# A change to a kernel

A Trainium2 kernel in Tile for eight cores. Each change is traced through the code before it is run; then its result is given, and at the end why.

## The inputs

From the reference program:

~~~python
kernel_name = 'mk_flamingo_gated_d1_seqx_r4_4d35fd'
~~~

The reference program's inputs, by name, type and shape, before any split over the cores:

~~~text
x: bfloat16 [16, 128, 512]
ctx_2048: bfloat16 [16, 128, 512]
g_xattn: bfloat16 [1]
g_ffn: bfloat16 [1]
L0_ffn_w_router: bfloat16 [512, 16]
L0_ffn_w_gate: bfloat16 [16, 512, 256]
L0_ffn_w_up: bfloat16 [16, 512, 256]
L0_ffn_w_down: bfloat16 [16, 256, 512]
L0_ffn_w_sh_gate: bfloat16 [512, 1408]
L0_ffn_w_sh_up: bfloat16 [512, 1408]
L0_ffn_w_sh_down: bfloat16 [1408, 512]
L0_ffn_w_sh_expert_gate: bfloat16 [512, 1]
~~~

## The kernel

This version passes the check below.

~~~python
import concourse.bass as bass
import concourse.tile as tile
from concourse import mybir
from concourse.libnrt import PhysicalAddress, get_dma_mask_from_physical, logical_to_physical_core_id
from concourse.masks import make_identity
BF = mybir.dt.bfloat16
F32 = mybir.dt.float32
I32 = mybir.dt.int32
ALU = mybir.AluOpType
ACT = mybir.ActivationFunctionType
GROUP = [list(range(8))]
NB, P, M = 2, 128, 512
E, F, SF = 16, 256, 1408
KT = 4
NSF = SF // 128
EPS = 1e-5
HM = 256
C = 96
SAFE = 64.0
T = NB * P
MAGIC = 0x5F3759DF - (2 << 23)
def input_shard_spec():
    ax = ("core_a", "core_b", "hbm")
    return {"x": (ax, None, None), "ctx_2048": (ax, None, None)}
def kernel(tc, ins, outs):
    nc = tc.nc
    out = outs[0]
    mult, add, sub = ALU.mult, ALU.add, ALU.subtract
    with (
        tc.sbuf_pool(name="wts", bufs=1) as wp,
        tc.sbuf_pool(name="cst", bufs=1) as cp,
        tc.sbuf_pool(name="work", bufs=2) as kp,
        tc.psum_pool(name="ps", bufs=1) as pp,
        tc.manual_schedule(engines={mybir.EngineType.PE}),
    ):
        cnt = [0]
        chk = [mybir.EngineType.PE, mybir.EngineType.DVE, mybir.EngineType.Activation]
        def bank(i, shape, dt=F32):
            cnt[0] += 1
            return pp.tile(shape, dt, name=f"bk{cnt[0]}", offset=2048 * i)
        x_sb = [cp.tile([P, M], BF, name=f"x{b}") for b in range(NB)]
        c_sb = [cp.tile([P, M], BF, name=f"c{b}") for b in range(NB)]
        gates = cp.tile([P, 2], BF, name="gates")
        wr = cp.tile([P, KT, 17], BF, name="wr")
        for b in range(NB):
            nc.sync.dma_start(out=x_sb[b][:], in_=ins["x"][b])
            nc.scalar.dma_start(out=c_sb[b][:], in_=ins["ctx_2048"][b])
        nc.sync.dma_start(out=gates[:, 0:1], in_=ins["g_xattn"].rearrange("(o k) -> o k", o=1).broadcast_to([P, 1]))
        nc.sync.dma_start(out=gates[:, 1:2], in_=ins["g_ffn"].rearrange("(o k) -> o k", o=1).broadcast_to([P, 1]))
        nc.sync.dma_start(out=wr[:, :, 0:16], in_=ins["L0_ffn_w_router"].rearrange("(k p) e -> p k e", p=P))
        nc.sync.dma_start(out=wr[:, :, 16:17], in_=ins["L0_ffn_w_sh_expert_gate"].rearrange("(k p) e -> p k e", p=P),
                          allow_slow_non_contiguous=True)
        wsgu = wp.tile([P, 2, KT, SF], BF, name="wsgu", tag="wsgu")
        wsd = wp.tile([P, NSF, M], BF, name="wsd", tag="wsd")
        nc.sync.dma_start(out=wsgu[:, 0], in_=ins["L0_ffn_w_sh_gate"].rearrange("(k p) f -> p k f", p=P))
        nc.sync.dma_start(out=wsgu[:, 1], in_=ins["L0_ffn_w_sh_up"].rearrange("(k p) f -> p k f", p=P))
        nc.sync.dma_start(out=wsd[:], in_=ins["L0_ffn_w_sh_down"].rearrange("(k p) f -> p k f", p=P))
        wg = wp.tile([P, E, KT, F], BF, name="wg")
        wu = wp.tile([P, E, KT, F], BF, name="wu")
        wd = wp.tile([P, E, 2, M], BF, name="wd")
        for e in range(E):
            nc.sync.dma_start(out=wg[:, e], in_=ins["L0_ffn_w_gate"][e].rearrange("(k p) f -> p k f", p=P))
            nc.sync.dma_start(out=wu[:, e], in_=ins["L0_ffn_w_up"][e].rearrange("(k p) f -> p k f", p=P))
            nc.sync.dma_start(out=wd[:, e], in_=ins["L0_ffn_w_down"][e].rearrange("(k p) f -> p k f", p=P))
        warm = cp.tile([P, 1], F32, name="warm")
        nc.vector.memset(warm[:], 0.0)
        nc.scalar.activation(warm[:], warm[:], ACT.Tanh)
        pidx = cp.tile([P, 1], I32, name="pidx")
        nc.gpsimd.iota(pidx[:], [[0, 1]], base=0, channel_multiplier=1)
        pbit = cp.tile([P, 1], I32, name="pbit")
        nc.vector.tensor_scalar(pbit[:], pidx[:], 16, None, op0=ALU.bitwise_and)
        mask = [cp.tile([P, 1], F32, name=f"mask{p}") for p in range(2)]
        nc.vector.tensor_scalar(mask[1][:], pbit[:], 1.0 / 16, None, op0=mult)
        lead = [nc.vector.tensor_scalar(mask[0][:], pbit[:], -1.0 / 16, 1.0, op0=mult, op1=add)]
        nhalf = cp.tile([P, 1], F32, name="nhalf")
        nc.gpsimd.memset(nhalf[:], -0.5)
        ones = [cp.tile([P, 32], BF, name=f"ones{p}") for p in range(2)]
        vt = [[cp.tile([P, KT, 4, 32], BF, name=f"vt{b}{p}") for p in range(2)] for b in range(NB)]
        ident = cp.tile([P, P], BF, name="ident")
        make_identity(nc, ident[:])
        for p in range(2):
            nc.gpsimd.memset(ones[p][:], 0.0)
            nc.gpsimd.memset(ones[p][:, 16 * p:16 * p + 16], 1.0)
        for p in range(2):
            nc.gpsimd.memset(vt[0][p][:], 0.0)
        tg = cp.tile([P, 2], F32, name="tg")
        tgh = cp.tile([P, 1], F32, name="tgh")
        def rsqrt(var, tag):
            ve = kp.tile([P, 1], F32, name="ve" + tag)
            nc.vector.tensor_scalar(ve[:], var, EPS, None, op0=add)
            rs = kp.tile([P, 1], F32, name="rs" + tag)
            nc.gpsimd.tensor_tensor(rs[:], ve[:], nhalf[:], op=ALU.pow)
            return rs
        q = [cp.tile([P, M], BF, name=f"q{b}") for b in range(NB)]
        km = [[cp.tile([P, M], BF, name=f"km{b}{p}") for p in range(2)] for b in range(NB)]
        q2 = [cp.tile([P, M], BF, name=f"q2{b}") for b in range(NB)]
        qs = [[q[b], q2[b]] for b in range(NB)]
        kone = [None]
        def behind(inst, other):
            tc.add_manual_dep(inst.ins, other.ins.name,
                              mybir.DependencyInfo(mybir.DependencyClass.NoSync, mybir.DependencyReason.DATA),
                              reason="order of the queue")
        def prep(b):
            st = kp.tile([P, 6], F32, name="sta")
            first = nc.vector.bn_stats(st[:], x_sb[b][:])
            behind(first, lead[0])
            mv = kp.tile([P, 2], F32, name="mva")
            nc.vector.bn_aggr(mv[:], st[:])
            rs = rsqrt(mv[:, 1:2], "a")
            k0 = nc.vector.tensor_scalar(km[b][0][:], c_sb[b][:], mask[0][:], None, op0=mult)
            lead[0] = nc.vector.tensor_scalar(q[b][:], x_sb[b][:], mv[:, 0:1], rs[:], op0=sub, op1=mult)
            if b == 0:
                behind(k0, first)
            k1 = nc.vector.tensor_scalar(km[b][1][:], c_sb[b][:], mask[1][:], None, op0=mult)
            behind(k1, lead[0])
            kone[0] = k1
            nc.gpsimd.tensor_copy(q2[b][:], q[b][:])
        def vprep(b):
            tp = bank(7, [P, KT, 4, 32], BF)
            for n in range(KT):
                nc.tensor.transpose(tp[:, n].rearrange("p a b -> p (a b)"), c_sb[b][:, n * P:(n + 1) * P], ident[:])
            for p in range(2):
                lead[0] = nc.vector.tensor_copy(vt[b][p][:, :, :, 16 * p:16 * p + 16], tp[:, :, :, 16 * p:16 * p + 16])
                behind(lead[0], kone[0])
        x1 = [cp.tile([P, M], F32, name=f"x1{b}") for b in range(NB)]
        xn = [cp.tile([P, M], BF, name=f"xn{b}") for b in range(NB)]
        xnT = cp.tile([P, KT, T], BF, name="xnT")
        st2 = [cp.tile([P, 2, 6], F32, name=f"st2{b}") for b in range(NB)]
        ok = cp.tile([1, 1], I32, name="ok")
        hblk = cp.tile([P, 8], BF, name="hblk")
        bq = cp.tile([P, NB, 2], F32, name="bq")
        def bounds(b):
            for j, t in enumerate((q[b], c_sb[b])):
                behind(nc.vector.tensor_reduce(bq[:, b, j:j + 1], t[:], axis=mybir.AxisListType.X, op=ALU.max,
                                               apply_absolute_value=True), kone[0])
        def decide(bk):
            pr = kp.tile([P, NB], BF, name="bpr")
            nc.vector.scalar_tensor_tensor(pr[:], bq[:, :, 0], 0.25, bq[:, :, 1], op0=mult, op1=mult)
            ps = bank(bk, [1, NB, 8])
            for b in range(NB):
                nc.tensor.matmul(ps[:, b], lhsT=pr[:, b:b + 1], rhs=hblk[:], start=True, stop=True)
            mx = kp.tile([1, 1], F32, name="bmx")
            nc.vector.tensor_reduce(mx[:], ps[:].rearrange("p a b -> p (a b)"), axis=mybir.AxisListType.X, op=ALU.max)
            nc.vector.tensor_scalar(ok[:], mx[:], SAFE, None, op0=ALU.is_le)
        def true_max():
            srow = [kp.tile([P, 1], F32, name=f"srow{p}", bufs=1) for p in range(2)]
            lowb = kp.tile([P, 1], I32, name="lowb", bufs=1)
            nc.vector.tensor_scalar(lowb[:], pidx[:], 15, None, op0=ALU.bitwise_and)
            for p in range(2):
                nc.vector.tensor_scalar(srow[p][:], lowb[:], 1.5, mask[1 - p][:], op0=ALU.is_le, op1=mult)
            for b in range(NB):
                nm = [xnT[:, :, p * P:(p + 1) * P] for p in range(2)]
                for p in range(2):
                    nc.vector.memset(nm[p], 0.0)
                    for g in range(4):
                        for mt in range(KT):
                            ps = bank(7, [P, M])
                            nc.tensor.matmul(ps[:], lhsT=q[b][32 * g:32 * g + 32, mt * P:(mt + 1) * P],
                                             rhs=km[b][p][32 * g:32 * g + 32, :], start=True, stop=True)
                            mx = kp.tile([P, 1], F32, name="tmx")
                            nc.vector.tensor_reduce(mx[:], ps[:], axis=mybir.AxisListType.X, op=ALU.max)
                            j = 32 * g + 16 * (1 - p)
                            nc.vector.tensor_scalar(nm[p][:, mt, j:j + 1], mx[:], -1.0, None, op0=mult)
                            nc.vector.scalar_tensor_tensor(nm[p][:, mt, j + 1:j + 2], mx[:], -1.0, nm[p][:, mt, j:j + 1],
                                                           op0=mult, op1=sub)
                for p in (1, 0):
                    tp = bank(7, [P, KT, P], BF)
                    for mt in range(KT):
                        nc.tensor.transpose(tp[:, mt], nm[p][:, mt, :], ident[:])
                    nc.vector.scalar_tensor_tensor(qs[b][p][:], q[b][:], mask[p][:], tp[:].rearrange("p a b -> p (a b)"),
                                                   op0=mult, op1=add)
                    nc.vector.tensor_scalar(km[b][p][:], km[b][p][:], srow[p][:], None, op0=add)
        pairs = [(b, h, p, n) for b in range(NB) for h in range(2) for p in range(2) for n in range(2)]
        sbank = [0]
        exps = []
        def emit_s(pr, into=None):
            b, h, p, npair = pr
            res = []
            for gp in range(2):
                ps = bank(2 * (sbank[0] % 3), [P, 2, M])
                sbank[0] += 1
                for n2 in range(2):
                    n = 2 * npair + n2
                    for j in range(2):
                        g = 2 * gp + j
                        nc.tensor.matmul(ps[:, j, n2 * HM:(n2 + 1) * HM],
                                         lhsT=km[b][p][32 * g:32 * g + 32, n * P:(n + 1) * P],
                                         rhs=qs[b][p][32 * g:32 * g + 32, h * HM:(h + 1) * HM], start=True, stop=True)
                if into is None:
                    pt = kp.tile([P, 2, M], BF, name="pt", tag="pt", bufs=4)[:]
                else:
                    pt = into[gp]
                exps.append(nc.scalar.activation(pt, ps[:], ACT.Exp, scale=0.25))
                res.append(pt)
            return res
        ab = {}
        def emit_pv(pr, pts, bk=6):
            b, h, p, npair = pr
            if p == 0 and npair == 0:
                ab[bk] = bank(bk, [P, 2, HM])
            for k in (1, 0):
                for gp in range(2):
                    for n2 in range(2):
                        n = 2 * npair + n2
                        for j in range(2):
                            g = 2 * gp + j
                            w = vt[b][p][:, n, g, :] if k == 0 else ones[p][:]
                            nc.tensor.matmul(ab[bk][32 * g:32 * g + 32, k, :], lhsT=w,
                                             rhs=pts[gp][:, j, n2 * HM:(n2 + 1) * HM],
                                             start=(k == 1 and p == 0 and n == 0), stop=(p == 1 and n == KT - 1),
                                             tile_position=(0, 32 * g), skip_group_check=True)
        def post_half(b, h, bk=6):
            last = b == NB - 1 and h == 1
            if last:
                o, sm = ab[bk][:, 0], ab[bk][:, 1]
            else:
                sb = kp.tile([P, 2, HM], F32, name="sb", bufs=1)
                nc.vector.tensor_copy(sb[:], ab[bk][:])
                o, sm = sb[:, 0], sb[:, 1]
            tt = kp.tile([P, HM], F32, name="tt", tag="tt", bufs=1)
            nc.vector.transpose(tt[:], sm)
            rc = kp.tile([P, 8, 2], F32, name="rc")
            nc.vector.reciprocal(rc[:], tt[:].rearrange("p (b s r) -> p b s r", b=8, s=2)[:, :, :, 0])
            r2 = kp.tile([P, 8, 2, 16], F32, name="r2", tag="r2", bufs=1)
            nc.vector.tensor_scalar(r2[:], rc[:].unsqueeze(3).broadcast_to([P, 8, 2, 16]), tg[:, 0:1], None, op0=mult)
            rr = kp.tile([P, HM], F32, name="rr", tag="tt", bufs=1)
            nc.vector.transpose(rr[:], r2[:].rearrange("p b s r -> p (b s r)"))
            on = kp.tile([P, HM], F32, name="on", tag="r2", bufs=1)
            nc.vector.tensor_tensor(on[:], o, rr[:], op=mult)
            cols = slice(h * HM, (h + 1) * HM)
            nc.vector.tensor_tensor(x1[b][:, cols], on[:], x_sb[b][:, cols], op=add)
            nc.vector.bn_stats(st2[b][:, h], x1[b][:, cols])
        def post_norm(b):
            mv = kp.tile([P, 2], F32, name="mvf")
            nc.vector.bn_aggr(mv[:], st2[b][:])
            rs = rsqrt(mv[:, 1:2], "f")
            nc.vector.tensor_scalar(xn[b][:], x1[b][:], mv[:, 0:1], rs[:], op0=sub, op1=mult)
        def post_tr(b, bk):
            tp = bank(bk, [P, KT, P], BF)
            for k in range(KT):
                nc.tensor.transpose(tp[:, k], xn[b][:, k * P:(k + 1) * P], ident[:])
            nc.vector.tensor_copy(xnT[:, :, b * P:(b + 1) * P], tp[:])
        comb = [cp.tile([P, E], BF, name=f"comb{b}") for b in range(NB)]
        msk = [cp.tile([P, E], BF, name=f"msk{b}") for b in range(NB)]
        pms = [cp.tile([P, E], BF, name=f"pm{b}") for b in range(NB)]
        fits = cp.tile([1, 1], I32, name="fits")
        G = [cp.tile([P, E, C], BF, name=f"G{b}") for b in range(NB)]
        GT = cp.tile([C, NB, E, P], BF, name="GT")
        wsl = cp.tile([C, E], F32, name="wsl")
        gate = [cp.tile([P, 1], F32, name=f"gt{b}") for b in range(NB)]
        def router(b, bk):
            lg = bank(bk, [P, 17])
            for k in range(KT):
                nc.tensor.matmul(lg[:], lhsT=xnT[:, k, b * P:(b + 1) * P], rhs=wr[:, k, :], start=k == 0, stop=k == KT - 1)
            ls = kp.tile([P, 17], F32, name="ls")
            nc.vector.tensor_copy(ls[:], lg[:])
            m8 = kp.tile([P, 8], F32, name="m8")
            nc.vector.max(m8[:], ls[:, 0:16])
            nc.vector.tensor_scalar(msk[b][:], ls[:, 0:16], m8[:, 3:4], None, op0=ALU.is_ge)
            nm = kp.tile([P, 1], F32, name="nm")
            nc.vector.tensor_scalar(nm[:], m8[:, 0:1], -1.0, None, op0=mult)
            ex = kp.tile([P, 16], F32, name="ex")
            nc.scalar.activation(ex[:], ls[:, 0:16], ACT.Exp, bias=nm[:])
            th = kp.tile([P, 1], F32, name="th")
            nc.scalar.activation(th[:], ls[:, 16:17], ACT.Tanh, scale=0.5)
            def weights():
                em = kp.tile([P, 16], F32, name="em")
                es = kp.tile([P, 1], F32, name="es")
                nc.vector.scalar_tensor_tensor(em[:], ls[:, 0:16], m8[:, 3:4], ex[:], op0=ALU.is_ge, op1=mult, accum_out=es[:])
                er = kp.tile([P, 1], F32, name="er")
                nc.vector.reciprocal(er[:], es[:])
                nc.vector.tensor_scalar(comb[b][:], em[:], er[:], tgh[:], op0=mult, op1=mult)
                g1 = kp.tile([P, 1], F32, name="g1")
                nc.vector.tensor_scalar(g1[:], th[:], 1.0, 0.5, op0=add, op1=mult)
                nc.vector.tensor_scalar(gate[b][:], g1[:], tgh[:], None, op0=mult)
            return weights
        def positions(b, bk):
            ps2 = bank(bk, [P, 2 * E])
            ps = ps2[:, 0:E]
            nc.tensor.matmul(ps, lhsT=ustr[:], rhs=msk[b][:], start=True, stop=b == 0)
            if b == 1:
                nc.tensor.matmul(ps, lhsT=uall[:], rhs=msk[0][:], start=False, stop=True)
                for b2 in range(NB):
                    nc.tensor.matmul(ps2[0:1, E:2 * E], lhsT=uall[:, 0:1], rhs=msk[b2][:], start=b2 == 0, stop=b2 == 1)
            pm = pms[b]
            nc.vector.scalar_tensor_tensor(pm[:], msk[b][:], -128.0, ps, op0=mult, op1=add)
            for e0 in (0, 8):
                nc.vector.tensor_tensor(G[b][:, e0:e0 + 8], pm[:, e0:e0 + 8].unsqueeze(2).broadcast_to([P, 8, C]),
                                        iot[:].unsqueeze(1).broadcast_to([P, 8, C]), op=ALU.is_equal)
            if b == 1:
                cm = kp.tile([1, 1], F32, name="cm")
                nc.vector.tensor_reduce(cm[:], ps2[0:1, E:2 * E], axis=mybir.AxisListType.X, op=ALU.max)
                nc.vector.tensor_scalar(fits[:], cm[:], float(C), None, op0=ALU.is_le)
        def gtrans(b, hf, bk):
            tp = bank(bk, [C, 8, P], BF)
            for e in range(8):
                nc.tensor.transpose(tp[:, e], G[b][:, 8 * hf + e, :], ident[:])
            nc.any.tensor_copy(GT[:, b, 8 * hf:8 * hf + 8, :], tp[:])
        def wslot(bk):
            ps = bank(bk, [C, E])
            for e in range(E):
                for b in range(NB):
                    nc.tensor.matmul(ps[:, e:e + 1], lhsT=G[b][:, e, :], rhs=comb[b][:, e:e + 1], start=b == 0, stop=b == 1)
            nc.vector.tensor_copy(wsl[:], ps[:])
        def gather(e):
            ps = bank(4 + e % 2, [P, KT, C])
            for k in range(KT):
                for b in range(NB):
                    nc.tensor.matmul(ps[:, k], lhsT=xn[b][:, k * P:(k + 1) * P], rhs=G[b][:, e, :], start=b == 0, stop=b == 1)
            xg = kp.tile([P, KT, C], BF, name="xg", bufs=3)
            nc.vector.tensor_copy(xg[:], ps[:])
            return xg
        def glu(act, gps, ups, shape, tag):
            th = kp.tile(shape, BF, name="th" + tag, tag="th" + tag)
            nc.scalar.activation(th[:], gps, ACT.Tanh, scale=0.5)
            sg = kp.tile(shape, BF, name="sg" + tag, tag="sg" + tag)
            nc.vector.scalar_tensor_tensor(sg[:], th[:], 1.0, gps, op0=add, op1=mult)
            nc.vector.tensor_tensor(act, sg[:], ups, op=mult)
        NU = (NSF + 1) // 2
        sacts = {}
        def sh_gu(u, b, bk):
            nf = min(2, NSF - 2 * u)
            gu = bank(bk, [P, 2, 2, P])
            for w in range(2):
                for f in range(nf):
                    i = 2 * u + f
                    for k in range(KT):
                        nc.tensor.matmul(gu[:, w, f], lhsT=wsgu[:, w, k, i * P:(i + 1) * P],
                                         rhs=xnT[:, k, b * P:(b + 1) * P], start=k == 0, stop=k == KT - 1)
            a = kp.tile([P, 2, P], BF, name="ash", tag="ash", bufs=7)
            glu(a[:, 0:nf], gu[:, 0, 0:nf], gu[:, 1, 0:nf], [P, nf, P], "s")
            sacts[u, b] = a
        def sh_down(u, b, acc):
            for f in range(min(2, NSF - 2 * u)):
                i = 2 * u + f
                nc.tensor.matmul(acc[:], lhsT=sacts[u, b][:, f], rhs=wsd[:, i, :], start=i == 0, stop=i == NSF - 1)
        def sh_add(b, acc):
            nc.vector.scalar_tensor_tensor(x1[b][:], acc[:], gate[b][:], x1[b][:], op0=mult, op1=add)
        ustr = cp.tile([P, P], BF, name="ustr")
        uall = cp.tile([P, P], BF, name="uall")
        iot = cp.tile([P, C], BF, name="iot")
        prep(0)
        pend = None
        wts0 = [None]
        okr = [None]
        def mid(i):
            if i == 1:
                prep(1)
                for p in range(2):
                    nc.gpsimd.memset(vt[1][p][:], 0.0)
                nc.gpsimd.memset(ustr[:], 1.0)
                nc.gpsimd.affine_select(out=ustr[:], in_=ustr[:], pattern=[[1, P]], compare_op=ALU.is_gt,
                                        fill=0.0, base=0, channel_multiplier=-1)
                nc.gpsimd.memset(uall[:], 1.0)
                nc.gpsimd.memset(hblk[:], 1.0)
                nc.gpsimd.affine_select(out=hblk[:], in_=hblk[:], pattern=[[-16, 8]], compare_op=ALU.is_ge,
                                        fill=0.0, base=0, channel_multiplier=1)
                nc.gpsimd.affine_select(out=hblk[:], in_=hblk[:], pattern=[[16, 8]], compare_op=ALU.is_ge,
                                        fill=0.0, base=15, channel_multiplier=-1)
                nc.gpsimd.iota(iot[:], [[1, C]], base=-128, channel_multiplier=0, allow_small_or_imprecise_dtypes=True)
                behind(nc.scalar.activation(tg[:], gates[:], ACT.Tanh), exps[0])
                nc.vector.tensor_scalar(tgh[:], tg[:, 1:2], 0.5, None, op0=mult)
            elif i == 2:
                bounds(0)
                bounds(1)
                vprep(1)
            elif i == 3:
                decide(7)
            elif i == 4:
                okr[0] = nc.values_load(ok[:], engines=chk, min_val=0, max_val=1,
                                        skip_runtime_bounds_check_because="a comparison result is 0 or 1")
                with tc.If(okr[0] == 0, preferred_fallthrough_block=False):
                    true_max()
            elif i == 6:
                with tc.If(okr[0] == 0, preferred_fallthrough_block=False):
                    redo(0)
            elif i == 8:
                with tc.If(okr[0] == 0, preferred_fallthrough_block=False):
                    redo(1)
                post_norm(0)
            elif i == 10:
                post_tr(0, 7)
            elif i == 11:
                wts0[0] = router(0, 7)
            elif i == 12:
                wts0[0]()
                sh_gu(0, 0, 7)
            elif i == 13:
                positions(0, 7)
            elif i == 14:
                sh_gu(1, 0, 7)
            elif i == 15:
                sh_gu(2, 0, 7)
        def redo(h):
            into = [G[j][:].rearrange("p e c -> p (e c)")[:, 0:2 * M].rearrange("p (a m) -> p a m", a=2) for j in range(2)]
            for pr in pairs[4 * h:4 * h + 4]:
                emit_pv(pr, emit_s(pr, into), 7)
            post_half(0, h, 7)
        for i, pr in enumerate(pairs):
            pts = emit_s(pr)
            if i == 0:
                vprep(0)
            else:
                emit_pv(*pend)
                if pend[0][2:] == (1, 1):
                    post_half(pend[0][0], pend[0][1])
            mid(i)
            pend = (pr, pts)
        emit_pv(*pend)
        post_half(1, 1)
        post_norm(1)
        sacc = [None, None]
        sacc[0] = bank(0, [P, M])
        sh_gu(3, 0, 2)
        sh_gu(4, 0, 3)
        sh_gu(5, 0, 4)
        for u in range(3):
            sh_down(u, 0, sacc[0])
        gtrans(0, 0, 5)
        for u in range(3, NU):
            sh_down(u, 0, sacc[0])
        post_tr(1, 7)
        wts1 = router(1, 5)
        sh_gu(0, 1, 2)
        wts1()
        gtrans(0, 1, 4)
        sh_gu(1, 1, 3)
        positions(1, 6)
        sh_add(0, sacc[0])
        sacc[1] = bank(1, [P, M])
        sh_gu(2, 1, 2)
        sh_down(0, 1, sacc[1])
        sh_gu(3, 1, 3)
        sh_down(1, 1, sacc[1])
        gtrans(1, 0, 7)
        sh_gu(4, 1, 2)
        sh_down(2, 1, sacc[1])
        gtrans(1, 1, 6)
        xgs = {0: gather(0)}
        sh_gu(5, 1, 3)
        sh_down(3, 1, sacc[1])
        wslot(7)
        xgs[1] = gather(1)
        def ex_gu(e, xg):
            gu = bank(2 + e % 2, [P, 2, 2, C])
            for w, W in ((0, wg), (1, wu)):
                for f in range(2):
                    for k in range(KT):
                        nc.tensor.matmul(gu[:, w, f], lhsT=W[:, e, k, f * P:(f + 1) * P], rhs=xg[:, k, :],
                                         start=k == 0, stop=k == KT - 1)
            a = kp.tile([P, 2, C], BF, name="aex", bufs=3)
            glu(a[:], gu[:, 0], gu[:, 1], [P, 2, C], "e")
            return a
        def ex_down(e, a):
            ps = bank(6 + e % 2, [C, M])
            for f in range(2):
                nc.tensor.matmul(ps[:], lhsT=a[:, f, :], rhs=wd[:, e, f, :], start=f == 0, stop=f == 1)
            if e % 2 == 0:
                ypair[0] = kp.tile([C, 2, M], BF, name="y", tag="pt" if e < 8 else "y", bufs=4)
            y = ypair[0][:, e % 2]
            nc.scalar.activation(y, ps[:], ACT.Copy, scale=wsl[:, e:e + 1])
            return y
        def spill():
            cr = [kp.tile([P, E], F32, name=f"cr{b}", bufs=1) for b in range(NB)]
            for b in range(NB):
                nc.vector.scalar_tensor_tensor(cr[b][:], pms[b][:], float(C - 128), comb[b][:], op0=ALU.is_ge, op1=mult)
            with tc.For_i(0, E) as e:
                one = bass.ds(e, 1)
                a = []
                for f in range(2):
                    gu = bank(2 + f, [P, 2, T])
                    for w, W in ((0, wg), (1, wu)):
                        for k in range(KT):
                            nc.tensor.matmul(gu[:, w], lhsT=W[:, one, k, f * P:(f + 1) * P].rearrange("p o f -> p (o f)"),
                                             rhs=xnT[:, k, :], start=k == 0, stop=k == KT - 1)
                    a.append(kp.tile([P, 2, P], BF, name="ash", tag="ash", bufs=7)[:].rearrange("p a b -> p (a b)"))
                    glu(a[f], gu[:, 0], gu[:, 1], [P, T], "s")
                for b in range(NB):
                    ps = bank(4 + b, [P, M])
                    for f in range(2):
                        nc.tensor.matmul(ps[:], lhsT=a[f][:, b * P:(b + 1) * P],
                                         rhs=wd[:, one, f, :].rearrange("p o f -> p (o f)"), start=f == 0, stop=f == 1)
                    nc.vector.scalar_tensor_tensor(x1[b][:], ps[:], cr[b][:, one], x1[b][:], op0=mult, op1=add)
        acts, ys, ypair = {}, {}, [None]
        acts[0] = ex_gu(0, xgs[0])
        sh_down(4, 1, sacc[1])
        sh_down(5, 1, sacc[1])
        sh_add(1, sacc[1])
        for e in range(E):
            if e + 2 < E:
                xgs[e + 2] = gather(e + 2)
            if e + 1 < E:
                acts[e + 1] = ex_gu(e + 1, xgs[e + 1])
            if e == E - 2:
                fitr = nc.values_load(fits[:], min_val=0, max_val=1,
                                         skip_runtime_bounds_check_because="a comparison result is 0 or 1")
            if e == E - 1:
                with tc.If(fitr == 0, preferred_fallthrough_block=False):
                    spill()
            ys[e] = ex_down(e, acts[e])
        NP = 4
        every = wp.tile([P, NP, 8, HM], BF, name="every", tag="wsgu")
        mine = wp.tile([P, NP, HM], BF, name="mine", tag="wsd")
        for i in range(NP):
            b, h = i // 2, i % 2
            acc = bank((0, 1, 2, 3)[i], [P, HM])
            for e in range(E):
                nc.tensor.matmul(acc[:], lhsT=GT[:, b, e, :], rhs=ys[e][:, h * HM:(h + 1) * HM], start=e == 0, stop=e == E - 1)
            nc.vector.tensor_tensor(mine[:, i], acc[:], x1[b][:, h * HM:(h + 1) * HM], op=add)
        ov = out.rearrange("(r b) p (h f) -> b h p r f", b=NB, h=2)
        with tc.collective(replica_groups=GROUP, shared_outs=[every[:]], sems=NP) as cc:
            for arm in tc.SwitchCoreId([mybir.EngineType.Pool, mybir.EngineType.SP]):
                me = arm.logical % 8
                base = arm.logical - me
                phys = [logical_to_physical_core_id(base + r, arm.node_id_4) for r in range(8)]
                if me == 0:
                    total = sum(bin(get_dma_mask_from_physical(phys[r], phys[0])).count("1") for r in range(1, 8))
                    cc.wait_entry_barrier(synchronizes=[])
                    for i in range(NP):
                        nc.sync.dma_start(out=ov[i // 2, i % 2, :, 0, :], in_=mine[:, i])
                        cc.wait_inc(cc.sems[i], total, acquire=[every[:, i]])
                        nc.sync.dma_start(out=ov[i // 2, i % 2, :, 1:8, :], in_=every[:, i, 1:8])
                else:
                    pa = PhysicalAddress.from_phys(phys[0], node_id=arm.node_id_4)
                    for i in range(NP):
                        cc.remote_dma(every[:, i, me], mine[:, i], remote_sem=cc.sems[i], pid=pa.pnc, routing_id=pa.rid,
                                      dma_engine_mask=get_dma_mask_from_physical(phys[me], phys[0]))
~~~

## The check

Each version is built for the chip and then run in the instruction-level simulator with its race detector on. The run must end, and the outputs must be finite and agree with the reference within bounds. A version can fail by a data race, a semaphore race, a deadlock, NaN or inf, wrong values, a read of memory that it has not written, or a refusal by the build. The simulator fills memory that was never written with NaN and refuses most reads of bytes that still belong to an earlier tile. Tile gives a tile its slot at its first write; tiles of one tag take their slots in the order in which the code first writes them, while other ready work may be reordered; a deadlock over slots is found when the kernel is built.

## Change 1, to the kernel above

~~~diff
--- before.py
+++ after.py
@@ -37,7 +37,7 @@
         chk = [mybir.EngineType.PE, mybir.EngineType.DVE, mybir.EngineType.Activation]
         def bank(i, shape, dt=F32):
             cnt[0] += 1
-            return pp.tile(shape, dt, name=f"bk{cnt[0]}", offset=2048 * i)
+            return pp.tile(shape, dt, name=f"bk{cnt[0]}", offset=int(2048 * i))
         x_sb = [cp.tile([P, M], BF, name=f"x{b}") for b in range(NB)]
         c_sb = [cp.tile([P, M], BF, name=f"c{b}") for b in range(NB)]
         gates = cp.tile([P, 2], BF, name="gates")
@@ -109,8 +109,7 @@
             rs = rsqrt(mv[:, 1:2], "a")
             k0 = nc.vector.tensor_scalar(km[b][0][:], c_sb[b][:], mask[0][:], None, op0=mult)
             lead[0] = nc.vector.tensor_scalar(q[b][:], x_sb[b][:], mv[:, 0:1], rs[:], op0=sub, op1=mult)
-            if b == 0:
-                behind(k0, first)
+            behind(k0, first if b == 0 else lead[0])
             k1 = nc.vector.tensor_scalar(km[b][1][:], c_sb[b][:], mask[1][:], None, op0=mult)
             behind(k1, lead[0])
             kone[0] = k1
@@ -316,24 +315,22 @@
             sg = kp.tile(shape, BF, name="sg" + tag, tag="sg" + tag)
             nc.vector.scalar_tensor_tensor(sg[:], th[:], 1.0, gps, op0=add, op1=mult)
             nc.vector.tensor_tensor(act, sg[:], ups, op=mult)
-        NU = (NSF + 1) // 2
         sacts = {}
-        def sh_gu(u, b, bk):
-            nf = min(2, NSF - 2 * u)
-            gu = bank(bk, [P, 2, 2, P])
+        def sh_gu(i0, nf, b, bk):
+            gu = bank(bk, [P, 2, nf, P])
             for w in range(2):
                 for f in range(nf):
-                    i = 2 * u + f
+                    i = i0 + f
                     for k in range(KT):
                         nc.tensor.matmul(gu[:, w, f], lhsT=wsgu[:, w, k, i * P:(i + 1) * P],
                                          rhs=xnT[:, k, b * P:(b + 1) * P], start=k == 0, stop=k == KT - 1)
-            a = kp.tile([P, 2, P], BF, name="ash", tag="ash", bufs=7)
-            glu(a[:, 0:nf], gu[:, 0, 0:nf], gu[:, 1, 0:nf], [P, nf, P], "s")
-            sacts[u, b] = a
-        def sh_down(u, b, acc):
-            for f in range(min(2, NSF - 2 * u)):
-                i = 2 * u + f
-                nc.tensor.matmul(acc[:], lhsT=sacts[u, b][:, f], rhs=wsd[:, i, :], start=i == 0, stop=i == NSF - 1)
+            a = kp.tile([P, nf, P], BF, name=f"ash{nf}", tag=f"ash{nf}", bufs=(7, 4)[nf - 1])
+            glu(a[:], gu[:, 0], gu[:, 1], [P, nf, P], f"s{nf}")
+            for f in range(nf):
+                sacts[i0 + f, b] = a[:, f]
+        def sh_down(i0, nf, b, acc):
+            for i in range(i0, i0 + nf):
+                nc.tensor.matmul(acc[:], lhsT=sacts[i, b], rhs=wsd[:, i, :], start=i == 0, stop=i == NSF - 1)
         def sh_add(b, acc):
             nc.vector.scalar_tensor_tensor(x1[b][:], acc[:], gate[b][:], x1[b][:], op0=mult, op1=add)
         ustr = cp.tile([P, P], BF, name="ustr")
@@ -359,7 +356,7 @@
                                         fill=0.0, base=15, channel_multiplier=-1)
                 nc.gpsimd.iota(iot[:], [[1, C]], base=-128, channel_multiplier=0, allow_small_or_imprecise_dtypes=True)
                 behind(nc.scalar.activation(tg[:], gates[:], ACT.Tanh), exps[0])
-                nc.vector.tensor_scalar(tgh[:], tg[:, 1:2], 0.5, None, op0=mult)
+                behind(nc.vector.tensor_scalar(tgh[:], tg[:, 1:2], 0.5, None, op0=mult), kone[0])
             elif i == 2:
                 bounds(0)
                 bounds(1)
@@ -378,19 +375,21 @@
                 with tc.If(okr[0] == 0, preferred_fallthrough_block=False):
                     redo(1)
                 post_norm(0)
-            elif i == 10:
+            elif i == 11:
                 post_tr(0, 7)
-            elif i == 11:
+            elif i == 12:
                 wts0[0] = router(0, 7)
-            elif i == 12:
+                sh_gu(0, 1, 0, 7.5)
+            elif i == 13:
                 wts0[0]()
-                sh_gu(0, 0, 7)
-            elif i == 13:
                 positions(0, 7)
+                sh_gu(1, 1, 0, 7.5)
             elif i == 14:
-                sh_gu(1, 0, 7)
+                sh_gu(2, 1, 0, 7)
+                sh_gu(3, 1, 0, 7.5)
             elif i == 15:
-                sh_gu(2, 0, 7)
+                sh_gu(4, 1, 0, 7)
+                sh_gu(5, 1, 0, 7.5)
         def redo(h):
             into = [G[j][:].rearrange("p e c -> p (e c)")[:, 0:2 * M].rearrange("p (a m) -> p a m", a=2) for j in range(2)]
             for pr in pairs[4 * h:4 * h + 4]:
@@ -411,34 +410,32 @@
         post_norm(1)
         sacc = [None, None]
         sacc[0] = bank(0, [P, M])
-        sh_gu(3, 0, 2)
-        sh_gu(4, 0, 3)
-        sh_gu(5, 0, 4)
-        for u in range(3):
-            sh_down(u, 0, sacc[0])
+        sh_gu(6, 2, 0, 2)
+        sh_gu(8, 2, 0, 3)
+        sh_gu(10, 1, 0, 4)
+        sh_down(0, 6, 0, sacc[0])
         gtrans(0, 0, 5)
-        for u in range(3, NU):
-            sh_down(u, 0, sacc[0])
+        sh_down(6, 5, 0, sacc[0])
         post_tr(1, 7)
         wts1 = router(1, 5)
-        sh_gu(0, 1, 2)
+        sh_gu(0, 2, 1, 2)
         wts1()
         gtrans(0, 1, 4)
-        sh_gu(1, 1, 3)
+        sh_gu(2, 2, 1, 3)
         positions(1, 6)
         sh_add(0, sacc[0])
         sacc[1] = bank(1, [P, M])
-        sh_gu(2, 1, 2)
-        sh_down(0, 1, sacc[1])
-        sh_gu(3, 1, 3)
-        sh_down(1, 1, sacc[1])
+        sh_gu(4, 2, 1, 2)
+        sh_down(0, 2, 1, sacc[1])
+        sh_gu(6, 2, 1, 3)
+        sh_down(2, 2, 1, sacc[1])
         gtrans(1, 0, 7)
-        sh_gu(4, 1, 2)
-        sh_down(2, 1, sacc[1])
+        sh_gu(8, 2, 1, 2)
+        sh_down(4, 2, 1, sacc[1])
         gtrans(1, 1, 6)
         xgs = {0: gather(0)}
-        sh_gu(5, 1, 3)
-        sh_down(3, 1, sacc[1])
+        sh_gu(10, 1, 1, 3)
+        sh_down(6, 2, 1, sacc[1])
         wslot(7)
         xgs[1] = gather(1)
         def ex_gu(e, xg):
@@ -473,8 +470,8 @@
                         for k in range(KT):
                             nc.tensor.matmul(gu[:, w], lhsT=W[:, one, k, f * P:(f + 1) * P].rearrange("p o f -> p (o f)"),
                                              rhs=xnT[:, k, :], start=k == 0, stop=k == KT - 1)
-                    a.append(kp.tile([P, 2, P], BF, name="ash", tag="ash", bufs=7)[:].rearrange("p a b -> p (a b)"))
-                    glu(a[f], gu[:, 0], gu[:, 1], [P, T], "s")
+                    a.append(kp.tile([P, 2, P], BF, name="ash2", tag="ash2", bufs=4)[:].rearrange("p a b -> p (a b)"))
+                    glu(a[f], gu[:, 0], gu[:, 1], [P, T], "s2")
                 for b in range(NB):
                     ps = bank(4 + b, [P, M])
                     for f in range(2):
@@ -483,8 +480,7 @@
                     nc.vector.scalar_tensor_tensor(x1[b][:], ps[:], cr[b][:, one], x1[b][:], op0=mult, op1=add)
         acts, ys, ypair = {}, {}, [None]
         acts[0] = ex_gu(0, xgs[0])
-        sh_down(4, 1, sacc[1])
-        sh_down(5, 1, sacc[1])
+        sh_down(8, 3, 1, sacc[1])
         sh_add(1, sacc[1])
         for e in range(E):
             if e + 2 < E:
~~~

### Trace

1. The hunks in the diff's order.
 - `bank`: the offset becomes `int(2048 * i)`, so a half index is possible.
 - `prep`: for b = 1, `k0` gets an ordering edge behind `lead[0]`, the q instruction.
 - `sh_gu`, `sh_down`: units become (i0, nf). The PSUM tile is `[P, 2, nf, P]`, and the tags are `ash1` (bufs 7) and `ash2` (bufs 4), with `ths1`/`sgs1`/`ths2`/`sgs2`.
 - `tgh`: gets an edge behind `kone[0]`.
 - `mid`: `post_tr` moves to 11 and `router` to 12. Six one-block units are placed at banks 7 and 7.5.
 - Tail: the units are regrouped, with banks 0 to 7 otherwise as before.
 - `spill`: uses `ash2` and tag "s2".
 - Last downs: `sh_down(8, 3, 1, sacc[1])`.

2. Ordering edges. Could `behind(k0, lead[0])` close a cycle for b = 1? k0 reads c_sb[1] and mask[0] and writes km[1][0]. The q instruction reads x_sb[1], mv and rs and writes q[1]. Neither needs the other's data, and q stands behind bn_stats, bn_aggr and rsqrt, none of which reads km. k1 is also behind q. The order q, {k0, k1} is acyclic. `kone[0]` at the `tgh` line is prep(1)'s k1, and prep(1) is called earlier in the same `mid(1)`. k1 does not need tgh. Both edges close.

3. Block coverage for b = 0. The calls give i = 0, 1, 2, 3, 4, 5 singly, then 6-7, 8-9 and 10, so blocks 0 to 10 = NSF = 11. The downs are `(0, 6)` and `(6, 5)`, also 0 to 10, with start at i = 0 and stop at i = 10. For b = 1 the units are 0-1, 2-3, 4-5, 6-7, 8-9 and 10, and the downs are (0,2), (2,2), (4,2), (6,2), (8,3), ending at 10. Each `sacts[i, b]` is set before its down. The values would be right if the memory were ordered.

4. SBUF slots. Tag `ash1` is written for blocks 0 to 5 and 10 of b = 0, which is seven slots. The eighth write, block 10 of b = 1, reuses block 0's slot, whose reader is `sh_down(0, 6, 0, ...)`, earlier on the PE. Tag `ash2` is written in the order 6b0, 8b0, 0b1, 2b1, 4b1, 6b1, 8b1. The fifth and sixth need 6b0 and 8b0 freed, and `sh_down(6, 5, 0, ...)` precedes them. The seventh needs 0b1 freed, and `sh_down(0, 2, 1, ...)` precedes it. The spill's two tiles reuse slots whose downs come before `sh_add(1, ...)`. No slot cycle appears. The space for ash falls: 7·512 = 3584 bytes before, 7·256 + 4·512 = 3840 after, plus two small pairs of 256-byte tiles. That growth is small.

5. Data before use in `mid`. `post_norm(0)` is at 8, `post_tr(0, 7)` at 11, and router and the first `sh_gu` at 12, so xnT[:, :, 0:128] is written before it is read. `wts0[0]()` at 13 follows router at 12. `positions(0, 7)` at 13 needs msk[0], made by router. `ustr` and `iot` come from mid(1). These close.

6. Geometry of bank 7. `bank(7, ...)` begins at byte 14336 and `bank(7.5, ...)` at 15360. A one-block unit is 2·1·128·4 = 1024 bytes, so it ends exactly at 16384 and stays inside PSUM. The router's `[P, 17]` takes 68 bytes and positions' `[P, 32]` takes 128, so bytes are disjoint between the halves. Whether the pool pads an explicitly placed tile to a whole bank is not printed. Each half starts at a 4-byte multiple and each matmul stays within one bank.

7. Accumulation bits. Could `start=True` in one half spoil a group in the other? The Trainium skill's PSUM page says that the first flag clears the bits of the whole bank over the written quadrants, leaving data alone. PE order is kept by `manual_schedule`. Router's four matmuls finish before `sh_gu(0, 1, 0, 7.5)` starts, and within a unit the w = 0 group ends before w = 1 begins. No group is open when another starts in bank 7. Sums survive.

8. Two engines in one bank. At 14 the code issues `sh_gu(2, 1, 0, 7)` and then `sh_gu(3, 1, 0, 7.5)`. Unit 2 has 8 matmuls into bytes 14336-15359, then ScalarE runs `nc.scalar.activation(th[:], gps, ACT.Tanh, scale=0.5)` on its first 512 bytes and VectorE reads both parts. Unit 3's 8 matmuls go into 15360-16383, directly after unit 2's on the PE. What makes unit 3 wait? Its bytes last belonged to unit 1 (at 13), whose readers are unit 1's tanh and two vector operations. Nothing about unit 2's readers is among those bytes. Unit 3's rhs and weights, xnT and wsgu, are long ready. So the PE may write bank 7 while ScalarE reads bank 7, on all 128 partitions. The PSUM page states that any two different engines on one bank and quadrant at once raise a collision, even at disjoint columns. Disjoint halves are therefore no protection.

9. Could the tracker still order them? The automatic same-bank serialization is described for accesses within one tensor, and between tensors safety rests on live tiles having disjoint banks. Each `bank()` call makes a fresh named tile, and the explicit offset now puts two live tiles in one bank. In the earlier code every tile used a whole-bank index, so the release of overlapping bytes always ordered successive users. That wait goes away between the halves. If dependencies were rounded to banks across tiles, the pairs would serialize and come out right; the printed lines do not show such rounding.

10. Other places with the same shape. At 12, `router(0, 7)` leaves `nc.vector.tensor_copy(ls[:], lg[:])` reading bank 7 while `sh_gu(0, 1, 0, 7.5)` writes it: the matmuls follow at once on the PE, and the copy needs the last router matmul. That overlap is almost direct. At 13, `positions` followed by `sh_gu(1, 1, 0, 7.5)` puts the `pm` read against PE writes. At 15 the pattern of 14 repeats. The tail units use whole banks and stay ordered; `post_tr(1, 7)` covers bytes of both kinds and waits for what it overlaps.

11. Weighing. Indices, slots, edges and accumulation bits hold. The fault met first is router's bank 7 read against the half-bank matmuls at 12, followed by three more of its kind. A refusal of the half offset, or serialization by bank, remains possible from lines not printed. The forecast is a PSUM bank conflict with nothing ordering it.

Verdict before the run: it fails with a data race (chance of passing: 36 in 100).

### Result

The version was refused by the build.

~~~text
AssertionError: offset=15360 for "bk121" in pool "ps" must be at least 0 and a multiple of 2048, the PSUM bank size
~~~

## Trying a fix

The build refuses `offset=15360` for tile `bk121` of pool `ps`, since a PSUM offset has to be a multiple of 2048. In `bank`, `int(2048 * i)` with i = 7.5 gives 15360, seven banks plus 1024 bytes. Counting the `bank` calls in code order, 120 precede `sh_gu(0, 1, 0, 7.5)` in `mid(12)`, the last of them `router(0, 7)`, so that call is number 121. The change set this off by passing 7.5; units 1, 3 and 5 carry the same slip. A repair has to supply whole-bank placement that also orders successive users of bank 7 across engines. Passing 7 keeps the one-block units and their places. Mending the four calls, instead of rounding inside `bank`, leaves no index that misstates its bank.

~~~diff
--- before.py
+++ after.py
@@ -380,15 +380,15 @@
             elif i == 12:
                 wts0[0] = router(0, 7)
-                sh_gu(0, 1, 0, 7.5)
+                sh_gu(0, 1, 0, 7)
             elif i == 13:
                 wts0[0]()
                 positions(0, 7)
-                sh_gu(1, 1, 0, 7.5)
+                sh_gu(1, 1, 0, 7)
             elif i == 14:
                 sh_gu(2, 1, 0, 7)
-                sh_gu(3, 1, 0, 7.5)
+                sh_gu(3, 1, 0, 7)
             elif i == 15:
                 sh_gu(4, 1, 0, 7)
-                sh_gu(5, 1, 0, 7.5)
+                sh_gu(5, 1, 0, 7)
         def redo(h):
             into = [G[j][:].rearrange("p e c -> p (e c)")[:, 0:2 * M].rearrange("p (a m) -> p a m", a=2) for j in range(2)]
~~~

All offsets become multiples of 2048. Every tile of bank 7 now starts at byte 14336, so each overlaps its predecessor and waits for its last reader; those readers need only earlier matmuls, so no cycle appears. The refusal came before scheduling and may hide a second fault: the edge that puts prep(1)'s `k0` behind the later-traced q instruction, or the new SBUF tags. Neither shows a cycle or a large space total, so a pass is likely. Chance of passing: 87 in 100.

The patched version passed the check.

The run confirms that whole-bank offsets clear the refusal and that the `k0` edge and the new SBUF tags build and pass with the other hunks; no run tested a hunk alone, and the patched version was not run on a chip. The patch cures the fault and keeps the one-block units. It gives up the half-bank placement, and with it the overlap of one unit's matmuls with the readers of the tile before it in bank 7. `int(...)` is now idle.

## Why change 1 failed

The rule that decides the case comes from the message: the pool takes an explicit PSUM offset only at the start of a bank. Before the change every `bank` call passed a whole index, so `offset=2048 * i` met it by construction. The shared start also made successive tiles of bank 7 overlap in bytes, so each waited for the last use of the earlier ones.

On a chip. The build refuses this version, so no program exists and nothing reaches a chip.

The trace in hindsight. Step 6 went wrong. It checked that a unit in the upper half ends at 16384 and that matmuls stay in one bank, but took the offset itself as allowed, leaving only tile padding open. Step 11 mentions a refusal only in passing. Step 1's "so a half index is possible" rests on the same assumption, and step 11's "fault met first" is wrong, since the assertion comes first.

The printed code gave the hint: `offset=2048 * i` had whole indices everywhere, and the `int(...)` served only the new 7.5. Tile pads a PSUM tile smaller than a bank to one bank, and two live tiles never share a bank, so a tile starting inside a bank goes against the allocator's unit.

Steps 8 to 10 rest on two live tiles in bank 7, which the build never admits; that collision was not run, and the patched version has no half-bank tiles. Step 10 also says that `post_tr(1, 7)` covers bytes of both kinds; its `[P, KT, P]` tile in BF takes 4·128·2 = 1024 bytes, so without padding, as steps 8 to 10 count, it covers only the lower half of the bank. Step 4 says that the space for ash falls, from 3584 bytes to 3840; it is a rise of 256. The block coverage in step 3 and the slot counts in step 4 recount correctly, and the order of step 2 passed with the patched version.

To carry over. When a change gives a PSUM tile an explicit offset inside a bank, check first whether the pool accepts it: here the offset must be a multiple of 2048 bytes, so two tiles cannot be placed in halves of one bank this way.
